# A change to a kernel

A Trainium2 kernel in raw Bass for eight cores. Each change is traced through the code before it is run; then its result is given, and at the end why.

## The inputs

From the reference program:

~~~python
kernel_name = 'mk_seq_preln_d4_jaxref_r8_8fc7a2'
~~~

The reference program's inputs, by name, type and shape, before any split over the cores:

~~~text
L0_attn_x: float32 [4, 512, 128]
L0_attn_g1: float32 [128]
L0_attn_b1: float32 [128]
L0_attn_Wqkv_a: float32 [128, 384]
L0_attn_bqkv_a: float32 [384]
L0_attn_Wp_a: float32 [128, 128]
L0_attn_bp_a: float32 [128]
L0_attn_Wqkv_s: float32 [128, 384]
L0_attn_bqkv_s: float32 [384]
L0_attn_Wo_s: float32 [128, 128]
L0_attn_bo_s: float32 [128]
L0_attn_Wo: float32 [128, 128]
L0_attn_bo: float32 [128]
L0_attn_gm: float32 [128]
L0_attn_bm: float32 [128]
L0_attn_W1: float32 [128, 512]
L0_attn_b1m: float32 [512]
L0_attn_W2: float32 [512, 128]
L0_attn_b2m: float32 [128]
L0_ffn_gate_w: float32 [8, 128]
L0_ffn_experts_gate_up: float32 [8, 352, 128]
L0_ffn_experts_down: float32 [8, 128, 176]
L0_ffn_shared_gate_w: float32 [352, 128]
L0_ffn_shared_up_w: float32 [352, 128]
L0_ffn_shared_down_w: float32 [128, 352]
L0_ffn_shared_expert_gate_w: float32 [1, 128]
L1_attn_ln_g: float32 [128]
L1_attn_ln_b: float32 [128]
L1_attn_qkv_w: float32 [384, 128]
L1_attn_qkv_b: float32 [384]
L1_attn_gate_w: float32 [128, 128]
L1_attn_gate_b: float32 [128]
L1_attn_proj_w: float32 [128, 128]
L1_attn_proj_b: float32 [128]
L1_ffn_gate_w: float32 [16, 128]
L1_ffn_gate_bias: float32 [16]
L1_ffn_Wg: float32 [16, 64, 128]
L1_ffn_Wu: float32 [16, 64, 128]
L1_ffn_Wd: float32 [16, 128, 64]
L1_ffn_Ws_g: float32 [128, 128]
L1_ffn_Ws_u: float32 [128, 128]
L1_ffn_Ws_d: float32 [128, 128]
L2_attn_ln_w: float32 [128]
L2_attn_ln_b: float32 [128]
L2_attn_Wi: float32 [64, 128]
L2_attn_bi: float32 [64]
L2_attn_Wf: float32 [64, 128]
L2_attn_bf: float32 [64]
L2_attn_Wz: float32 [64, 128]
L2_attn_bz: float32 [64]
L2_attn_Wo: float32 [64, 128]
L2_attn_bo: float32 [64]
L2_attn_Wp: float32 [128, 64]
L2_attn_bp: float32 [128]
L2_ffn_W_fc: float32 [512, 128]
L2_ffn_W_proj: float32 [128, 512]
L3_attn_wq: float32 [128, 128]
L3_attn_bq: float32 [128]
L3_attn_wk: float32 [128, 128]
L3_attn_bk: float32 [128]
L3_attn_wv: float32 [128, 128]
L3_attn_bv: float32 [128]
L3_attn_wo: float32 [128, 128]
L3_attn_bo: float32 [128]
L3_ffn_router_w: float32 [128, 8]
L3_ffn_router_b: float32 [8]
L3_ffn_w1: float32 [8, 128, 512]
L3_ffn_b1: float32 [8, 512]
L3_ffn_gate: float32 [8, 512]
L3_ffn_w2: float32 [8, 512, 128]
L3_ffn_b2: float32 [8, 128]
L3_ffn_sw1: float32 [128, 256]
L3_ffn_sb1: float32 [256]
L3_ffn_sgate: float32 [256]
L3_ffn_sw2: float32 [256, 128]
L3_ffn_sb2: float32 [128]
L3_ffn_shared_weight: float32 []
L3_ffn_ln_g: float32 [128]
L3_ffn_ln_b: float32 [128]
~~~

## The kernel

This version passes the check below. Parts that the changes do not touch are left out, as marked.

~~~python
from contextlib import ExitStack
import numpy as np
import concourse.bass as bass
from concourse import mybir
F32 = mybir.dt.float32
BF16 = mybir.dt.bfloat16
ALU = mybir.AluOpType
ACT = mybir.ActivationFunctionType
AX = mybir.AxisListType
P = 128
B, L, D, H = 4, 512, 128, 16
CORES = 8
CORES_PER_SEQ = CORES // B
E = D // H
NT = L // P
HALVES = 2
TPH = NT // HALVES
HALF = L // HALVES
OWN = L // CORES_PER_SEQ
OWN_TILES = OWN // P
VW = 32
GROUPS = H // 4
SCALE = float(E) ** -0.5
# ... lines 24 to 30 left out
def stacked_rows(g):
    first = 64 * (g // 4) + g % 4
    return slice(first, first + 4 * E, 4)
MOE = {"L0": dict(blocks=14, experts=8, table=9, topk=2),
# ... lines 35 to 86 left out
    nothing = np.full((P, P), NEG)
# ... lines 88 to 102 left out
def lay_out(x):
# ... lines 104 to 185 left out
    down = padded(np.concatenate([g["L0_ffn_experts_down"].transpose(1, 0, 2).reshape(D, -1),
# ... lines 187 to 190 left out
    down = np.concatenate([g["L1_ffn_Wd"].transpose(1, 0, 2).reshape(D, -1), g["L1_ffn_Ws_d"]], 1)
# ... lines 192 to 208 left out
    for core in range(CORES):
# ... lines 210 to 222 left out
def program(nc, T, at, shapes):
    with ExitStack() as ctx:
# ... lines 225 to 232 left out
        def S(name):
            if name in ONCE:
                return ONCE[name]
            if name not in phase["sems"]:
                phase["sems"][name] = phase["open"].enter_context(nc.semaphore(name.replace(".", "_")))
            return phase["sems"][name]
# ... lines 239 to 241 left out
        def end_phase(last=False):
# ... lines 243 to 250 left out
        PS = ctx.enter_context(nc.psum_tensor("PS", [P, 8, 512], F32))
        X = sb("X", [P, NT, D])
# ... lines 253 to 256 left out
        AT = sb("AT", [P, L])
        XS, OUT, QN = A2[:, 0:OWN_TILES, :], A2[:, OWN_TILES:, :], AT[:, 0:OWN]
        NTT = sb("NTT", [P, L])
        T0 = sb("T0", [P, L])
# ... lines 261 to 272 left out
        PR = sb("PR", [P, 8, 512])
# ... lines 274 to 278 left out
        N_INTO, N_DOWN = ({n: shapes[kind + n][1] for n in MOE} for kind in ("in", "down"))
        EARLY = sb("EARLY", [P, N_INTO["L0"] + N_DOWN["L0"]])
        assert N_DOWN["L3"] <= N_INTO["L0"] + N_DOWN["L0"]
        INTO = {"L0": EARLY[:, 0:N_INTO["L0"]], "L1": sb("into_L1", [P, N_INTO["L1"]]),
                "L3": sb("into_L3", [P, N_INTO["L3"]])}
        DOWN = {"L0": EARLY[:, N_INTO["L0"]:], "L1": sb("down_L1", [P, N_DOWN["L1"]]), "L3": EARLY[:, 0:N_DOWN["L3"]]}
# ... lines 285 to 316 left out
        def cf(name, a=0, b=None):
            o, n, r = at["cf"][name]
            return CF[:, o + a:o + (n if b is None else b)]
# ... lines 320 to 322 left out
        def row(name):
            o, n, r = at["rows"][name]
            return ROWS[0:1, o:o + n]
        def row_by(name, n):
            return row(name).unsqueeze(1).to_broadcast([1, n, P])
        def half(h):
            return slice(HALF * h, HALF * (h + 1))
        def tile(t):
            return slice(P * t, P * (t + 1))
        def bank(i):
            return PS[:, i, :]
        def hbank(i):
            return PS[:, i, 0:HALF]
# ... lines 336 to 359 left out
        def half_tiles(nt, hf):
            return range(nt // HALVES * hf, nt // HALVES * (hf + 1))
# ... lines 362 to 365 left out
        def vector_norm(v, k, link, before=None):
            src, nt, _ = NORMS[k]
            for hf in range(HALVES):
# ... lines 369 to 376 left out
                ts = slice(nt // HALVES * hf, nt // HALVES * (hf + 1))
# ... lines 378 to 383 left out
            for pos, which in enumerate(RSTDS[k]):
                dst = A2 if which == "second" else tok(T1) if k == "n0m" else A
                rstd = 5 if which == "second" else 1
                for hf in range(HALVES):
                    v.wait_ge(S("norm_rstd"), RSTD_AT[k] + len(RSTDS[k]) * hf + pos + 1)
                    for t in half_tiles(nt, hf):
                        v.tensor_scalar(dst[:, t, :], src[:, t, :], moments[:, t, 0:1], small[:, rstd, t:t + 1],
                                        ALU.subtract, ALU.mult).then_inc(S(k + "_" + which), 1)
        def gpsimd_norm(g, k):
            nt, n = NORMS[k][1], len(RSTDS[k])
            for hf in range(HALVES):
                ts = slice(nt // HALVES * hf, nt // HALVES * (hf + 1))
                g.wait_ge(S("norm_var"), RSTD_AT[k] + n * (hf + 1))
                if n == 1:
                    var, factor = (0, 1) if RSTDS[k] == ("first",) else (4, 5)
                    i = g.tensor_tensor(small[:, factor, ts], small[:, var, ts], small[:, 7, ts], ALU.pow)
                else:
# ... lines 401 to 408 stand in the diff
                pe.matmul(bank(b), cb("ident"), cb("mask_k"), start=True, stop=True, skip_group_check=True)
# ... lines 410 to 416 stand in the diff
                for hf in range(HALVES):
                    pe.wait_ge(S(k + ("_second" if src is A2 else "_first")), nt // HALVES * (hf + 1))
# ... lines 419 to 424 stand in the diff
            _, nt, results = NORMS[k]
            for s, (_, dst, affine) in enumerate(results):
                for hf in range(HALVES):
# ... lines 428 to 432 left out
                    else:
                        i = act.activation(dst[:, cols], turned, ACT.Identity, bias=affine[1], scale=affine[0])
# ... lines 435 to 444 left out
        def tensor_values(pe, a, hf):
            if a == "s":
                pe.wait_ge(S("a.v_in"), hf + 1)
            pe.matmul(hbank(4 + hf), row("ones"), row_by(a + "_bv", TPH), start=True, stop=True,
                      skip_group_check=True)
# ... lines 450 to 453 left out
        def tensor_qkv(pe, a):
# ... lines 455 to 462 left out
            if a == "l":
                for hf in range(HALVES):
                    wait_norm(pe, "n1", hf + 1)
# ... lines 466 to 478 left out
                    last = pe.matmul(PS[:, 6 + hf, t:t + 1], T2[:, tile(TPH * hf + t)], cf("ones"),
                                     start=(t == 0), stop=True, skip_group_check=True)
# ... lines 481 to 515 left out
        def scalar_qk(act, a):
# ... lines 517 to 522 left out
            def made(hf):
                for i in makes(a, hf):
                    n = count(a, hf, i)
                    dst, e, src = (T0, T1)[i][:, half(hf)], (T2, T3)[i][:, half(hf)], hbank(2 * i + hf)
                    bias = w(lay, a + ("_bq", "_bk")[i])
# ... lines 528 to 536 left out
            def made_s(i):
                act.wait_ge(S("a.p2"), both("a", 1))
                act.wait_ge(S("s.qk"), i + 1)
                if i == 0:
                    act.wait_ge(S("s.bias"), 1)
                bias, scale = (vec[:, 2:3], SCALE) if i == 0 else (w(lay, "s_bk"), 1.0)
# ... lines 543 to 554 left out
            elif a == "s":
                for i in range(2):
                    made_s(i)
            else:
# ... lines 559 to 565 stand in the diff
            return QM[:, TPH * hf:TPH * (hf + 1), j, :]
        def only(j):
            return cf("one_of_four", j, j + 1)
        def second_parts(act, a, hf):
# ... lines 570 to 585 left out
        def gpsimd_parts(g, chain, step):
# ... lines 587 to 594 left out
            else:
                hf, first = divmod(2 * (step - 4), 4)
# ... lines 597 to 602 left out
        def vector_qk(v, a, link):
            lay = LAYER[a]
            if a == "s":
                v.tensor_scalar(vec[:, 2:3], w("L0", "s_bq"), SCALE, None, ALU.mult).then_inc(S("s.bias"), 1)
# ... lines 607 to 611 left out
            def gated(hf):
                hs, ts = half(hf), slice(TPH * hf, TPH * (hf + 1))
                v.wait_ge(S("l.gate_mean"), hf + 1)
                link(v.tensor_scalar(GM[:, ts], PS[:, 6 + hf, 0:TPH], EPS, None, ALU.add))
                v.reciprocal(GM[:, ts], GM[:, ts]).then_inc(S("l.gate_inverse"), 1)
                v.wait_ge(S("l.gate_row"), hf + 1)
                link(v.tensor_tensor(T3[:, hs], hbank(6 + hf), T2[:, hs], ALU.mult))
                for i, (dst, bias) in enumerate(((T0, "_bq"), (T1, "_bk"))):
                    v.wait_ge(S("l.qk"), count(a, hf, i))
                    v.scalar_tensor_tensor(out=dst[:, hs], in0=hbank(2 * i + hf), scalar=w(lay, a + bias),
                                           in1=T3[:, hs], op0=ALU.add, op1=ALU.mult).then_inc(S("l.z"), 1)
# ... lines 623 to 652 left out
        def stack(eng, a, by, stages=range(4)):
            if a == "a" and by != "ACT":
                eng.wait_ge(S("zero_a"), 2)
            for stage, g in ISSUED[a][by]:
                if stage not in stages:
                    continue
                hf, part = STAGES[a][stage]
                c, heads = half(hf), slice(HPH * part, HPH * (part + 1))
                of = slice(HPH * E * part, HPH * E * (part + 1))
                q, k = Q_PARTS[g], K_PARTS[g]
                for n in sorted({q, k} if a != "f" or hf else {k}):
                    eng.wait_ge(S(a + f".p{n}"), both(a, hf))
                to = QK[a][stacked_rows(g), heads, :, c]
                parts = all_parts(a)[of, q:3 + k + 1:3 + k - q, c]
                if a == "f" and hf == 0:
                    to, parts = KS[a][stacked_rows(g), heads, c], parts_of(a, 1, k)[of, c]
                eng.dma_start(to, parts).then_inc(S(a + f".stacked{hf}{part}_{by}"), 16)
# ... lines 670 to 675 left out
        STEPS, UNITS = 8, 4
# ... lines 677 to 679 left out
        LEAD, TURN = {"a": 10, "f": 11}, {"a": 3, "f": 2}
# ... lines 681 to 686 left out
        def score_1(pe, a, n):
            step, u = divmod(n, UNITS)
            t, first = place(a, step)
# ... lines 690 to 692 left out
            if a == "a":
                lo = 1 if t == 0 else 0
                for j in range(2):
                    h = first + 2 * u + j
                    last = pe.matmul(PS[:, b, 256 * j + 128 * lo:256 * (j + 1)], QS[a][:, h, tile(t)],
                                     KS[a][:, h, P * (t - 1 + lo):P * (t + 1)], start=True, stop=True,
                                     skip_group_check=True)
# ... lines 700 to 749 left out
        def sync_max(sp, a, which=range(STEPS)):
            for step in which:
                t, first = place(a, step)
                sp.wait_ge(S(a + ".m_rows"), step + 1)
                sp.dma_start(QS[a][M_ROW:M_ROW + 3, first:first + HEADS[a], query_tile(a, t)], MR[0:3 * HEADS[a], :]
                             ).then_inc(S(a + ".m_in"), 16)
        def score_2(pe, a, n):
            step, u = divmod(n, UNITS)
            t, first = place(a, step)
# ... lines 759 to 763 left out
            if a == "a":
                pe.matmul(bank(b), cb("ident"), cb("mask_k0" if t == 0 else "mask_k"), start=True, stop=True,
                          skip_group_check=True)
# ... lines 767 to 804 left out
        def copy_out(act, a, o):
# ... lines 806 to 811 left out
            else:
                t, first = place(a, o)
                i = act.activation(BIG[:, first // 4, tile(t)], PS[:, 5 + o % 2, 0:P], ACT.Copy)
            i.then_inc(S(a + ".out"), 1)
        def steps(a):
            for s in range(-LEAD[a], ALL_UNITS):
                one = s + LEAD[a]
                turn = one // UNITS - 1 if one % UNITS == TURN[a] and one >= UNITS and one // UNITS <= STEPS else None
                if a == "a" and one // UNITS == 1:
                    turn = 0 if one == UNITS else None
                yield s, (one if one < ALL_UNITS else None), turn
        def tensor_softmax(pe, a):
# ... lines 824 to 827 left out
            keep_warm(pe, a + ".s1", 3)
            if a == "f":
                pe.wait_ge(S("m_zero"), 1)
            for s, one, turn in steps(a):
                if s == 0:
                    pe.wait_ge(S(a + ".v_in"), HALVES)
                    if a == "a":
# ... lines 835 to 846 stand in the diff
                    tensor_values(pe, "s", 0)
                if turn is not None and (a == "f" or turn):
                    turn_max(pe, a, turn)
# ... lines 850 to 859 left out
            values(pe, a, ALL_UNITS // PER[a] - 1)
        def scalar_softmax(act, a):
            every = 4 * PER[a]
# ... lines 863 to 868 stand in the diff
                        copy_out(act, a, s // every - 1)
            copy_out(act, a, ALL_UNITS // every - 1)
        def vector_softmax(v, a, link):
# ... lines 872 to 879 left out
        def k_turned(a, hf):
            first = HALF * hf if a == "s" else 0
# ... lines 882 to 895 left out
                last = pe.transpose(k_turned(a, hf)[:, tile(t)], T1[:, tile(TPH * hf + t)], cf("ident"))
# ... lines 897 to 930 left out
        def tensor_linear(pe, a):
# ... lines 932 to 957 left out
            for n in range(NT):
                if a == "s" and n == 1:
                    pe.wait_ge(S("a.ot"), 3)
# ... lines 961 to 967 left out
                    for i in range(GROUPS * (n + 1), GROUPS * (n + 2)):
                        tensor_linear_products(pe, a, i)
                if n == 0 and a == "l":
# ... lines 971 to 976 stand in the diff
            pe.matmul(PS[:, 6, half(hf)], w("L0", "Wp_a"), OT[:, half(hf)], start=True, stop=True
                      ).then_inc(S("a.proj"), 1)
        def vector_k_turned(v, a, hf):
            v.wait_ge(S(a + ".k_turned"), hf + 1)
            v.tensor_copy(T2[:, half(hf)], k_turned(a, hf)).then_inc(S(a + ".k_in"), 1)
        def vector_linear(v, a, link):
            mask = cf("causal").unsqueeze(1).to_broadcast([P, 4, P])
# ... lines 984 to 1038 left out
        GATHERS = {"a": ((0, 1, 0, 2), (7, 5, 2, 1), (3, 3, 3, 1)),
# ... lines 1040 to 1044 left out
        def gather_columns(a, step):
            first, n = GATHERS[a][step][2:]
# ... lines 1047 to 1053 left out
        def tensor_gather(pe, a, step):
            first, n = GATHERS[a][step][2:]
# ... lines 1056 to 1082 left out
        def tensor_bias(pe, bias, hf, nt=NT):
            per = nt // HALVES
            pe.matmul(PS[:, 4 + hf, 0:P * per], row("ones"), row_by(bias, per), start=True, stop=True,
                      skip_group_check=True)
        def tensor_back(pe, name, bias, lhs, rhs, depth=1, ready=None, nt=NT, late=(), early=False):
# ... lines 1088 to 1092 left out
            for hf in range(HALVES):
# ... lines 1094 to 1097 left out
                for t in range(per):
                    for k in range(depth):
                        last = pe.matmul(PS[:, 4 + hf, tile(t)], lhs(k, per * hf + t), rhs(k),
                                         start=(not bias and t == 0 and k == 0), stop=True,
                                         skip_group_check=True)
                last.then_inc(S(name), 1)
        def vector_back(v, name, dst, other, link, hf, nt=NT):
            per = nt // HALVES
            v.wait_ge(S(name), hf + 1)
            ts = slice(per * hf, per * (hf + 1))
# ... lines 1108 to 1110 left out
        TILES = {"L0": NT, "L1": NT, "L3": OWN_TILES}
        Y_BANK = 6
        def gate_block(m, b):
            return INTO[m][:, 2 * P * b:2 * P * b + P]
        def up_block(m, b):
            return INTO[m][:, 2 * P * b + P:2 * P * (b + 1)]
# ... lines 1117 to 1127 left out
        def turn_weights(pe, m, b):
            pe.wait_ge(S(m + ".cp"), 1)
            out = bank(b).bitcast(BF16)
            for t in range(TILES[m]):
                last = pe.transpose(out[0:3 * MOE[m]["table"], tile(t)], parts_by_tile(m)[:, t, :], cb("ident"))
            last.then_inc(S(m + ".ct_turned"), 1)
        def copy_weights(act, m, b):
            t3, n = 3 * MOE[m]["table"], P * TILES[m]
            act.wait_ge(S(m + ".ct_turned"), 1)
            act.activation(CT[0:t3, 0:n], bank(b).bitcast(BF16)[0:t3, 0:n], ACT.Copy).then_inc(S(m + ".ct_in"), 1)
# ... lines 1138 to 1145 stand in the diff
            return PR[:, 2 + b % 2, :]
        def GATED(b):
            home, i = divmod(b % GATED_SLOTS, 4)
            return (PR[:, 4 + i, :], BIG[:, i, :], QM[:, i, :, :].rearrange("p j q -> p (j q)"))[home]
        def tensor_experts(pe, m):
# ... lines 1151 to 1166 stand in the diff
                pe.matmul(weight_bank(m, b), HOT[m][:, tile(b)], CT[0:t3, :], start=True, stop=True
                          ).then_inc(S(m + ".weights"), 1)
# ... lines 1169 to 1191 stand in the diff
                if b >= 2:
                    act.wait_ge(S(m + ".gated"), b - 1)
                act.activation(SILU(b), bank(2 * (b % 2)), ACT.Silu).then_inc(S(m + ".silu"), 1)
            for b in range(AHEAD[m] - 1):
                silu(b)
            copy_weights(act, m, 4)
            for b in range(AHEAD[m] - 1, MOE[m]["blocks"]):
                silu(b)
            scalar_copy_y(act, m)
        def gated(v, m, b):
            v.wait_ge(S(m + ".silu"), b + 1)
            v.wait_ge(S(m + ".gate_up"), 2 * b + 2)
            if b >= GATED_SLOTS:
                v.wait_ge(S(m + ".hid"), b - GATED_SLOTS + 1)
            v.tensor_tensor(GATED(b), SILU(b), bank(2 * (b % 2) + 1), ALU.mult).then_inc(S(m + ".gated"), 1)
        def vector_experts(v, m):
            blocks = MOE[m]["blocks"]
            def hidden(b):
                v.wait_ge(S(m + ".gated"), b + 1)
                v.wait_ge(S(m + ".weights"), b + 1)
                if b >= 2:
# ... lines 1213 to 1221 stand in the diff
                    hidden(b)
# ... lines 1223 to 1244 stand in the diff
        FRONT = (0, 1, 2, 7)
        def tensor_experts_3(pe):
            t3, E1 = 3 * MOE["L3"]["table"], MOE["L3"]["table"]
            tensor_router(pe, "L3")
            pe.wait_ge(S("experts_L3"), 3 * 16)
            def products(p):
                if p == 3:
                    pe.wait_ge(S("L3.lg"), 1)
                elif p >= 4:
                    pe.wait_ge(S("L3.gelu"), 2 * (p - 3))
                for i in range(2):
                    last = pe.matmul(PS[:, FRONT[p % 4], OWN * i:OWN * (i + 1)], INTO["L3"][:, tile(2 * p + i)],
                                     AT[:, 0:OWN], start=True, stop=True, skip_group_check=True)
                last.then_inc(S("L3.front"), 1)
            def weights(e):
                if e >= 2:
                    pe.wait_ge(S("L3.hid"), PAIRS_PER_EXPERT * (e - 1))
                pe.matmul(PS[:, 3 + e % 2, 0:OWN], HOT["L3"][:, tile(e)], CT[0:t3, 0:OWN], start=True, stop=True
                          ).then_inc(S("L3.weights"), 1)
            def down(p):
                pe.wait_ge(S("L3.hid"), p + 1)
# ... lines 1266 to 1273 stand in the diff
            for t in range(OWN_TILES):
                last = pe.transpose(PS[0:E1, 5, tile(t)], CW[:, t, 0:E1], cf("ident"))
            last.then_inc(S("L3.c_turned"), 1)
            products(5)
            pe.wait_ge(S("L3.ct_in"), 1)
            weights(0)
            weights(1)
# ... lines 1281 to 1293 stand in the diff
            def gelu(p):
                if p >= 4:
                    act.wait_ge(S("L3.hid"), p - 3)
                act.wait_ge(S("L3.front"), p + 1)
                for i in range(2):
                    n = 2 * p + i
                    act.activation(PR[:, p % 4, OWN * i:OWN * (i + 1)], PS[:, FRONT[p % 4], OWN * i:OWN * (i + 1)],
                                   ACT.Gelu, bias=b1g[:, n:n + 1], scale=w("L3", "gate", n, n + 1)
# ... lines 1302 to 1306 left out
            act.activation(C32[0:E1, :], PS[0:E1, 5, 0:OWN], ACT.Copy).then_inc(S("L3.c_in"), 1)
# ... lines 1308 to 1310 left out
        def vector_experts_3(v):
            for p in range(PAIRS):
                e = p // PAIRS_PER_EXPERT
                v.wait_ge(S("L3.gelu"), 2 * (p + 1))
                v.wait_ge(S("L3.weights"), e + 1)
                if p >= 4:
                    v.wait_ge(S("L3.down"), p - 3)
                v.tensor_tensor(PR[:, 4 + p % 4, :].rearrange("p (i q) -> p i q", i=2),
                                PR[:, p % 4, :].rearrange("p (i q) -> p i q", i=2),
                                PS[:, 3 + e % 2, 0:OWN].unsqueeze(1).to_broadcast([P, 2, OWN]), ALU.mult
                                ).then_inc(S("L3.hid"), 1)
        def vector_last_norm(v):
            y = PS[:, 4:4 + OWN_TILES, 0:D]
            scaled = T1[:, 0:OWN].rearrange("p (t d) -> p t d", t=OWN_TILES)
            for t in range(OWN_TILES):
                v.wait_ge(S("L3.y_turned"), t + 1)
# ... lines 1327 to 1338 left out
        def rank_of(v, link, s, n, k, before, out, scratch, scratch2, halfway):
            G = s.shape[1]
# ... lines 1341 to 1343 left out
            bf = before.rearrange("p (i j) -> p i j", i=n).unsqueeze(1).to_broadcast(whole)
            s1 = scratch[:, 0:G * n * n].rearrange("p (g i j) -> p g i j", g=G, i=n)
# ... lines 1346 to 1396 left out
                link(v.tensor_tensor(sfc, sc, w("L1", "router1_b").unsqueeze(1).to_broadcast([P, nt, 16]), ALU.add))
# ... lines 1398 to 1460 left out
        def scalar_route(act, m):
            lg, sc, _, tmp = route_views(m)
            act.wait_ge(S(m + ".lg"), 1)
            act.activation(sc, tmp, ACT.Sigmoid if m == "L1" else ACT.Exp).then_inc(S(m + ".sg"), 1)
            if m == "L0":
                act.activation(small[:, 6, :], lg[:, :, 8], ACT.Exp, scale=-1.0).then_inc(S("L0.sw"), 1)
# ... lines 1467 to 1473 stand in the diff
        CELL, CELL_TANH = T0[0:N, :], T1[0:N, :]
        WALL_FIRST = at["L0"]["first"][0]
        CF_FIRST = at["cf"]["causal"][0]
        block = begin_phase()
        @block.sync
        def _(sp):
            sp.dma_start(flat(X), T["x"]).then_inc(S("x_in"), 16)
            sp.dma_start(WALL["L0"][:, 0:WALL_FIRST], T["wL0"][:, 0:WALL_FIRST]).then_inc(S("wall_L0_first"), 16)
            sp.dma_start(CB[:, :], T["cb"]).then_inc(S("cb_in"), 16)
            sp.dma_start(CF[:, CF_FIRST:], T["cf"][:, CF_FIRST:]).then_inc(S("cf_in"), 16)
            sp.dma_start(WALL["L0"][:, WALL_FIRST:], T["wL0"][:, WALL_FIRST:]).then_inc(S("wall_L0"), 16)
# ... lines 1485 to 1494 stand in the diff
            def bring_first(m):
                g.dma_start(INTO[m][:, :], T["in" + m]).then_inc(S("experts_" + m), 16)
                g.dma_start(HOT[m][:, :], T["hot" + m]).then_inc(S("experts_" + m), 16)
            def bring_down(m):
                g.dma_start(DOWN[m][:, :], T["down" + m]).then_inc(S("experts_" + m), 16)
# ... lines 1500 to 1510 left out
            g.wait_ge(S("a.m_in"), 16 * STEPS)
# ... lines 1512 to 1524 left out
            g.wait_ge(S("norm_rstd"), RSTD_AT["n1"])
# ... lines 1526 to 1530 left out
            g.wait_ge(S("L0.down"), MOE["L0"]["blocks"])
            bring_down("L3")
            g.wait_ge(S("norm_rstd"), RSTD_AT["n1f"])
# ... lines 1534 to 1541 left out
            g.wait_ge(S("L1.cp"), 1)
            g.tensor_tensor(flat(X), flat(X), flat(A), ALU.add).then_inc(S("x_plus_norm"), 1)
        @block.scalar
        def _(act):
            link = Link(act, S("scalar_chain"))
            act.dma_start(CF[:, 0:CF_FIRST], T["cf"][:, 0:CF_FIRST]).then_inc(S("ident_in"), 16)
# ... lines 1548 to 1551 left out
            act.activation(words("a", 1), small[:, 7, 0:1].unsqueeze(2).to_broadcast([P, H, HALF]), ACT.Copy, scale=0.0
                           ).then_inc(S("zero_a"), 1)
            act.wait_ge(S("wall_L0_first"), 16)
            scalar_norm(act, "n0")
# ... lines 1556 to 1561 stand in the diff
            scalar_norm(act, "n0m")
            for n in range(8):
                hf, m = divmod(n, 4)
                act.wait_ge(S("mlp.up"), n + 1)
                act.activation(BIG[:, m, half(hf)], hbank(m), ACT.Gelu, bias=w("L0", "b1m", m, m + 1)
                               ).then_inc(S("mlp.gelu"), 1)
            scalar_ready(link, ACT.Exp)
            scalar_norm(act, "n0f")
# ... lines 1570 to 1581 left out
        def _(v):
# ... lines 1583 to 1594 left out
            v.tensor_copy(T2[:, :], bank(K_TURNED["s"][0])).then_inc(S("s.k_in"), HALVES)
# ... lines 1596 to 1600 left out
                v.scalar_tensor_tensor(out=flat(A2)[:, half(hf)], in0=hbank((1, 7)[hf]), scalar=w("L0", "bo_s"),
                                       in1=flat(A2)[:, half(hf)], op0=ALU.add, op1=ALU.add
                                       ).then_inc(S("s.sum"), 1)
# ... lines 1604 to 1619 left out
        def _(pe):
# ... lines 1621 to 1625 left out
            def mlp_bias():
                pe.wait_ge(S("norm_stats"), TILES_AT["n0m"] + TPH + 1)
# ... lines 1628 to 1646 left out
            tensor_back(pe, "mixed", "bo", lambda k, t: flat(A2)[:, tile(t)], lambda k: w("L0", "Wo"),
                        ready=lambda hf: pe.wait_ge(S("s.sum"), hf + 1), early=True)
            tensor_norm(pe, "n0m", mlp_bias)
            for n in range(8):
                hf, m = divmod(n, 4)
                if n < 2:
                    wait_norm(pe, "n0m", n + 1)
# ... lines 1654 to 1657 left out
            tensor_back(pe, "mlp.back", "b2m", lambda k, t: BIG[:, k, tile(t)],
                        lambda k: w("L0", "W2", P * k, P * (k + 1)), depth=4,
                        ready=lambda hf: pe.wait_ge(S("mlp.gelu"), 4 * (hf + 1)), early=True)
            tensor_norm(pe, "n0f")
            tensor_experts(pe, "L0")
            tensor_norm(pe, "n1")
            tensor_qkv(pe, "l")
            tensor_linear_start(pe, "l")
            tensor_linear(pe, "l")
            tensor_back(pe, "l.back", "proj_b", lambda k, t: OT[:, tile(t)], lambda k: w("L1", "proj_w"),
# ... lines 1668 to 1673 stand in the diff
        @block.sync
        def _(sp):
            stack(sp, "f", "SP")
            sync_max(sp, "f")
            for t in range(OWN_TILES):
                sp.wait_ge(S("x_final"), t + 1)
                sp.dma_start(T["out"][:, tile(t)], OUT[:, t, :]).then_inc(S("out_done"), 16)
            sp.wait_ge(S("out_done"), 16 * OWN_TILES)
        @block.gpsimd
        def _(g):
# ... lines 1684 to 1687 left out
            g.tensor_tensor(b1g[:, :], w("L3", "b1"), w("L3", "gate"), ALU.mult).then_inc(S("L3.b1g"), 1)
            for step in range(SPIKE_STEPS):
                n = HALVES * step + 1
                g.wait_ge(S("spk.step"), n + 1)
                if step >= 2:
                    g.wait_ge(S("spk.counted"), n - 3)
                g.tensor_scalar(SPIKES(n), (T0, T1)[step % 2][:, half(1)], -1.0, None, ALU.is_lt
                                ).then_inc(S("spk.spiked_too"), 1)
# ... lines 1696 to 1700 left out
            g.tensor_scalar(flat(XO), flat(X)[:, half(0)], OWN_IN[:, 0:1], None, ALU.mult).then_inc(S("own_parts"), 1)
            g.tensor_scalar(XS.rearrange("p t d -> p (t d)"), flat(X)[:, half(1)], OWN_IN[:, 1:2], None, ALU.mult).then_inc(S("own_parts"), 1)
# ... lines 1703 to 1711 left out
        def _(act):
# ... lines 1713 to 1733 left out
            for step in range(SPIKE_STEPS):
# ... lines 1735 to 1739 left out
                act.activation(sign, (T0, T1)[step % 2][:, half(0)], ACT.Sign, scale=-0.5,
                               bias=small[:, 7, 0:1]).then_inc(S("spk.sign"), 1)
# ... lines 1742 to 1754 left out
        def _(v):
# ... lines 1756 to 1779 left out
            for n in range(8):
                v.wait_ge(S("spk.relu"), n + 1)
                v.scalar_tensor_tensor(out=BIG[:, n % 4, half(n // 4)], in0=hbank(n % 4), scalar=0.0,
                                       in1=PR[:, n % 4, 0:HALF], op0=ALU.max, op1=ALU.mult).then_inc(S("spk.h"), 1)
            def membrane(hf, step):
                return (T0, T1)[step % 2][:, half(hf)]
            for hf in range(HALVES):
                v.wait_ge(S("spk.back"), hf + 1)
                v.tensor_scalar(membrane(hf, 0), hbank(4 + hf), -1.0, None, ALU.mult).then_inc(S("spk.step"), 1)
            for step in range(1, SPIKE_STEPS):
                for hf in range(HALVES):
                    v.wait_ge(S("spk.step"), HALVES * (step - 1) + hf + 1)
                    v.scalar_tensor_tensor(out=T3[:, half(hf)], in0=membrane(hf, step - 1), scalar=0.9,
                                           in1=hbank(4 + hf), op0=ALU.mult, op1=ALU.subtract
                                           ).then_inc(S("spk.decay"), 1)
                for hf in range(HALVES):
                    v.wait_ge(S("spk.decay"), HALVES * (step - 1) + hf + 1)
                    if step >= 2:
                        v.wait_ge(S(("spk.sign", "spk.spiked_too")[hf]), step - 1)
                    v.scalar_tensor_tensor(out=membrane(hf, step), in0=membrane(hf, step - 1), scalar=-1.0,
                                           in1=T3[:, half(hf)], op0=ALU.is_lt, op1=ALU.add
                                           ).then_inc(S("spk.step"), 1)
            def spikes(hf):
                v.wait_ge(S("spk.counted"), HALVES * (SPIKE_STEPS - 1) + hf + 1)
                ts = slice(TPH * hf, TPH * (hf + 1))
# ... lines 1805 to 1810 left out
            vector_norm(v, "n3", link, spikes)
# ... lines 1812 to 1814 left out
            vector_norm(v, "n3f", link, lambda hf: (hf and vector_gather(v, "f", 1, link),
                                                    vector_back(v, "f.back", XO, XO, link, hf, OWN_TILES)))
            vector_route(v, "L3", link)
            link(v.tensor_tensor(XO[:, :, :], XO[:, :, :],
                                 w("L3", "ln_b3").unsqueeze(1).to_broadcast([P, OWN_TILES, D]), ALU.add))
            vector_experts_3(v)
# ... lines 1821 to 1829 stand in the diff
                pe.matmul(PS[0:N, GATE_BANKS[i], :], w("L2", m), NTT[:, :], start=(i >= 2), stop=True,
# ... lines 1831 to 1837 stand in the diff
            for n in range(8):
                hf, m = divmod(n, 4)
                if n < 2:
                    wait_norm(pe, "n2f", n + 1)
                if n >= 4:
                    pe.wait_ge(S("spk.h"), n - 3)
                pe.matmul(hbank(n % 4), w("L2", "W_fc", P * m, P * (m + 1)), AT[:, half(hf)],
                          start=True, stop=True).then_inc(S("spk.up"), 1)
            tensor_back(pe, "spk.back", None, lambda k, t: BIG[:, k, tile(t)],
                        lambda k: w("L2", "W_proj", P * k, P * (k + 1)), depth=4,
                        ready=lambda hf: pe.wait_ge(S("spk.h"), 4 * (hf + 1)))
            for n in range(HALVES * SPIKE_STEPS):
                keep_warm(pe, "spk", 3)
                pe.wait_ge(S(("spk.spiked", "spk.spiked_too")[n % HALVES]), n // HALVES + 1)
                pe.matmul(hbank(6 + n % HALVES), cb("ident"), SPIKES(n), start=(n < HALVES), stop=True,
                          skip_group_check=True).then_inc(S("spk.counted"), 1)
            tensor_norm(pe, "n3")
# ... lines 1855 to 1866 left out
            tensor_norm(pe, "n3f")
            tensor_experts_3(pe)
        end_phase(last=True)
# ... lines 1870 to 1883 left out
~~~

## The check

Each version is built for the chip and then run in the instruction-level simulator with its race detector on. The run must end, and the outputs must be finite and agree with the reference within bounds. A version can fail by a data race, a semaphore race, a deadlock, NaN or inf, wrong values, a read of memory that it has not written, or a refusal by the build. The simulator fills memory that was never written with NaN and refuses most reads of bytes that still belong to an earlier tile.

## Change 1, to the kernel above

~~~diff
--- before.py
+++ after.py
@@ -401,8 +401,8 @@
                     i = g.tensor_tensor(small[:, 1:6:4, ts], small[:, 0:5:4, ts],
                                         small[:, 7, ts].unsqueeze(1).to_broadcast([P, 2, nt // HALVES]), ALU.pow)
                 i.then_inc(S("norm_rstd"), n)
-        WARM = {"x": 8, "n0m": 7, "n0f": 9, "n1": 13, "n1f": 10, "n2": 9, "last": 6, "n2f": 12, "n3": 12, "n3f": 9, "a.s1": 2, "f.s1": 16,
-                "lead": 1, "s.ot": 4, "l.ot": 4, "f.ot": 2, "l.turn": 8, "g.back": 22, "spk": 2,
+        WARM = {"x": 8, "n0m": 7, "n0f": 9, "n1": 13, "n1f": 10, "n2": 9, "last": 6, "tail": 4, "between": 2, "f.lead": 2, "n2f": 12, "n3": 12, "n3f": 5, "a.s1": 4, "f.s1": 20,
+                "lead": 1, "s.ot": 4, "l.ot": 4, "f.ot": 6, "l.turn": 8, "g.back": 22, "spk": 2,
                 "L3.ct": 1, "L3.weights": 3}
         def keep_warm(pe, what, b):
             for _ in range(WARM[what]):
@@ -410,7 +410,7 @@
         def tensor_norm(pe, k, between=None):
             _, nt, results = NORMS[k]
             if k in WARM:
-                keep_warm(pe, k, 3 if k == "n3" else 6)
+                keep_warm(pe, k, {"n3": 3, "n2": 7}.get(k, 6))
             if between:
                 between()
             for s, (src, _, affine) in enumerate(results):
@@ -419,6 +419,8 @@
                     for i, t in enumerate(half_tiles(nt, hf)):
                         last = pe.transpose(PS[:, 2 * s + hf, tile(i)], src[:, t, :], cf("ident"))
                     last.then_inc(S("norm_turned"), 1)
+                    if hf == 0 and k in ("n0f", "n1f", "n2f", "n3"):
+                        keep_warm(pe, "between", 3 if k == "n3" else 6)
         def scalar_ready(link, fn):
             link(link.eng.activation(vec[:, 1:2], small[:, 7, 0:1], fn))
         def scalar_norm(act, k):
@@ -559,7 +561,8 @@
                 for hf in range(HALVES):
                     made(hf)
                     second_parts(act, a, hf)
-                stack(act, a, "ACT")
+                if a == "f":
+                    stack(act, a, "ACT")
         def queries(hf):
             return tok(T0)[:, TPH * hf:TPH * (hf + 1), :]
         def spread_queries(hf, j):
@@ -835,12 +838,13 @@
                         pe.wait_ge(S("s.v_in"), HALVES)
                 if a == "a" and turn == 0:
                     pe.wait_ge(S("s.relu"), 2)
+                    keep_warm(pe, "between", 3)
                     turn_max(pe, a, turn)
                 if one in HEADS_COME[a]:
                     for stage in HEADS_COME[a][one]:
                         wait_stacked(pe, a, stage)
                 if s < 0:
-                    keep_warm(pe, "lead", 3)
+                    keep_warm(pe, "lead" if a == "a" else "f.lead", 3)
                 if one is not None:
                     score_1(pe, a, one)
                 if a == "a" and one == UNITS - 1:
@@ -863,6 +867,8 @@
             for s, _, turn in steps(a):
                 if turn is not None:
                     copy_max(act, a, turn)
+                    if a == "a" and turn == 0:
+                        stack(act, a, "ACT", range(3, 4))
                 if s >= 0:
                     exp_2(act, a, s)
                     if s % every == PER[a] + 1 and s >= every:
@@ -971,6 +977,7 @@
                     tensor_turn_k(pe, a, 1)
                 if n == 0 and a == "s":
                     tensor_proj(pe, 1)
+            keep_warm(pe, "tail", 0)
             tensor_gather(pe, a, NT - 1)
         def tensor_proj(pe, hf):
             wait_ot(pe, "a", hf)
@@ -1138,8 +1145,11 @@
         AHEAD = {"L0": 6, "L1": 9}
         GATED_SLOTS = 12
         WEIGHT_BANKS = {"L0": (4, 7), "L1": (4, 7, 0, 1)}
+        LAST_WEIGHTS = {"L0": {10: 0, 11: 1, 12: 4, 13: 7}, "L1": {}}
         def weight_bank(m, b):
-            return bank(WEIGHT_BANKS[m][b % len(WEIGHT_BANKS[m])])
+            return bank(LAST_WEIGHTS[m].get(b, WEIGHT_BANKS[m][b % len(WEIGHT_BANKS[m])]))
+        BY_TOKEN = 2
+        TOKEN_BANKS = (5, 2)
         def HID(b):
             return PR[:, b % 2, :]
         def SILU(b):
@@ -1151,16 +1161,22 @@
             blocks, t3 = MOE[m]["blocks"], 3 * MOE[m]["table"]
             tensor_router(pe, m)
             pe.wait_ge(S("experts_" + m), 3 * 16)
-            def products(b):
-                s = b % 2
+            def gate_product(b):
                 if b >= 2:
                     pe.wait_ge(S(m + ".gated"), b - 1)
-                pe.matmul(bank(2 * s), gate_block(m, b), AT[:, :], start=True, stop=True
+                pe.matmul(bank(2 * (b % 2)), gate_block(m, b), AT[:, :], start=True, stop=True
                           ).then_inc(S(m + ".gate_up"), 1)
-                pe.matmul(bank(2 * s + 1), up_block(m, b), AT[:, :], start=True, stop=True
+            def up_product(b):
+                pe.matmul(bank(2 * (b % 2) + 1), up_block(m, b), AT[:, :], start=True, stop=True
                           ).then_inc(S(m + ".gate_up"), 1)
+            def products(b):
+                gate_product(b)
+                up_product(b)
             def weights(b):
-                if b >= spare:
+                if b in LAST_WEIGHTS[m]:
+                    pe.wait_ge(S(m + ".gated"), blocks - 1)
+                    pe.wait_ge(S(m + ".hid"), blocks - 4)
+                elif b >= spare:
                     pe.wait_ge(S(m + ".hid"), b - spare + 1)
                 elif b >= 2:
                     pe.wait_ge(S(m + ".gated"), blocks)
@@ -1169,23 +1185,50 @@
             def down(b):
                 pe.wait_ge(S(m + ".hid"), b + 1)
                 pe.matmul(bank(Y_BANK), DOWN[m][:, tile(b)], HID(b), start=(b == 0),
-                          stop=(b == blocks - 1)).then_inc(S(m + ".down"), 1)
+                          stop=(b == blocks - BY_TOKEN - 1)).then_inc(S(m + ".down"), 1)
+            def last_down(hf):
+                for b in range(blocks - BY_TOKEN, blocks):
+                    pe.wait_ge(S(m + ".hid"), b + 1)
+                    if hf and b == blocks - BY_TOKEN:
+                        pe.wait_ge(S(m + ".gated"), blocks)
+                    for i, t in enumerate(half_tiles(NT, hf)):
+                        last = pe.matmul(PS[:, TOKEN_BANKS[hf], tile(i)], HID(b)[:, tile(t)], DOWN[m][:, tile(b)],
+                                         start=(b == blocks - BY_TOKEN and i == 0), stop=True, skip_group_check=True)
+                    if hf == HALVES - 1:
+                        last.then_inc(S(m + ".down"), 1)
             ahead, spare = AHEAD[m], len(WEIGHT_BANKS[m])
             for b in range(ahead - 1):
                 products(b)
             turn_weights(pe, m, 4)
-            products(ahead - 1)
+            gate_product(ahead - 1)
             pe.wait_ge(S(m + ".ct_in"), 1)
-            for b in range(spare):
-                weights(b)
-            for first in range(0, blocks, 2):
-                for b in range(first, min(first + 2, blocks)):
+            weights(0)
+            weights(1)
+            up_product(ahead - 1)
+            early = sorted(LAST_WEIGHTS[m])
+            for first in range(0, blocks - BY_TOKEN, 2):
+                for b in range(first, min(first + 2, blocks - BY_TOKEN)):
                     down(b)
+                    if b == 0:
+                        for other in range(2, spare):
+                            weights(other)
                 for b in range(first + spare, min(first + spare + 2, blocks)):
-                    weights(b)
+                    if b not in early:
+                        weights(b)
                 for b in range(first + ahead, min(first + ahead + 2, blocks)):
                     products(b)
-            tensor_turn_y(pe, m)
+                    if b == blocks - 1:
+                        for late in early:
+                            weights(late)
+            for hf in range(HALVES):
+                last_down(hf)
+                add_y(pe, m, hf)
+        def add_y(pe, m, hf):
+            pe.wait_ge(S(m + ".y"), hf + 1)
+            for i, t in enumerate(half_tiles(NT, hf)):
+                last = pe.matmul(PS[:, TOKEN_BANKS[hf], tile(i)], T0[:, tile(t)], cf("ident"), start=False, stop=True,
+                                 skip_group_check=True)
+            last.then_inc(S(m + ".y_turned"), 1)
         def scalar_experts(act, m):
             def silu(b):
                 act.wait_ge(S(m + ".gate_up"), 2 * b + 1)
@@ -1213,9 +1256,10 @@
                     v.wait_ge(S(m + ".down"), b - 1)
                 v.tensor_tensor(HID(b), GATED(b), weight_bank(m, b), ALU.mult).then_inc(S(m + ".hid"), 1)
             done = GATED_IN_ROUTE[m]
-            for b in range(done, AHEAD[m]):
+            for b in range(done, AHEAD[m] - 1):
                 gated(v, m, b)
             hidden(0)
+            gated(v, m, AHEAD[m] - 1)
             hidden(1)
             for first in range(0, blocks, 2):
                 for b in range(first + 2, min(first + 4, blocks)):
@@ -1223,22 +1267,16 @@
                 for b in range(first + AHEAD[m], min(first + AHEAD[m] + 2, blocks)):
                     gated(v, m, b)
         def scalar_copy_y(act, m):
-            act.wait_ge(S(m + ".down"), PAIRS if m == "L3" else MOE[m]["blocks"])
+            act.wait_ge(S(m + ".down"), PAIRS - 1 if m == "L3" else MOE[m]["blocks"] - BY_TOKEN)
             for hf in range(HALVES):
                 cols = half_of(TILES[m], hf)
                 act.activation(T0[:, cols], bank(Y_BANK)[:, cols], ACT.Copy).then_inc(S(m + ".y"), 1)
-        def tensor_turn_y(pe, m):
-            for hf in range(HALVES):
-                pe.wait_ge(S(m + ".y"), hf + 1)
-                for i, t in enumerate(half_tiles(TILES[m], hf)):
-                    last = pe.transpose(PS[:, 4 + hf, tile(i)], T0[:, tile(t)], cf("ident"))
-                last.then_inc(S(m + ".y_turned"), 1)
         def vector_add_experts(v, m, link, hf):
             v.wait_ge(S(m + ".y_turned"), hf + 1)
             if m == "L1":
                 v.wait_ge(S("x_plus_norm"), 1)
             ts = slice(TPH * hf, TPH * (hf + 1))
-            link(v.tensor_tensor(X[:, ts, :], X[:, ts, :], hbank(4 + hf).rearrange(
+            link(v.tensor_tensor(X[:, ts, :], X[:, ts, :], hbank(TOKEN_BANKS[hf]).rearrange(
                 "p (t d) -> p t d", t=TPH), ALU.add))
         PAIRS = MOE["L3"]["blocks"] // 2
         PAIRS_PER_EXPERT = L3_PER_EXPERT // 2
@@ -1266,8 +1304,17 @@
                 for i in range(2):
                     last = pe.matmul(PS[:, Y_BANK, 0:OWN], DOWN["L3"][:, tile(2 * p + i)],
                                      PR[:, 4 + p % 4, OWN * i:OWN * (i + 1)], start=False,
-                                     stop=(p == PAIRS - 1 and i == 1))
+                                     stop=(p == PAIRS - 2 and i == 1))
                 last.then_inc(S("L3.down"), 1)
+            def last_down(t):
+                p = PAIRS - 1
+                pe.wait_ge(S("L3.hid"), p + 1)
+                for i in range(2):
+                    pe.matmul(PS[:, 4 + t, 0:D], PR[:, 4 + p % 4, OWN * i + P * t:OWN * i + P * (t + 1)],
+                              DOWN["L3"][:, tile(2 * p + i)], start=(i == 0), stop=True, skip_group_check=True)
+                pe.wait_ge(S("L3.y"), t + 1)
+                pe.matmul(PS[:, 4 + t, 0:D], T0[:, tile(t)], cf("ident"), start=False, stop=True,
+                          skip_group_check=True).then_inc(S("L3.y_turned"), 1)
             for p in range(5):
                 products(p)
             turn_weights(pe, "L3", 3)
@@ -1281,13 +1328,14 @@
             pe.wait_ge(S("L3.c_in"), 1)
             pe.matmul(PS[:, Y_BANK, 0:OWN], w("L3", "b2"), C32[0:E1, :], start=True, stop=False)
             products(6)
-            for p in range(PAIRS):
+            for p in range(PAIRS - 1):
                 down(p)
                 if p + 7 < PAIRS:
                     products(p + 7)
                 if p % PAIRS_PER_EXPERT == 1 and p // PAIRS_PER_EXPERT + 2 < E1:
                     weights(p // PAIRS_PER_EXPERT + 2)
-            tensor_turn_y(pe, "L3")
+            for t in range(OWN_TILES):
+                last_down(t)
         def scalar_experts_3(act):
             E1 = MOE["L3"]["table"]
             act.wait_ge(S("L3.b1g"), 1)
@@ -1467,7 +1515,7 @@
         def SPIKES(n):
             return PR[:, 6 + n % 2, :].bitcast(BF16)[:, HALF * (n // 2 % 2):HALF * (n // 2 % 2 + 1)]
         N = 64
-        GATE_BANKS = (2, 3, 7, 0)
+        GATE_BANKS = (3, 6, 7, 0)
         LOG_IN, LOG_KEEP, IN_GATE, KEEP_GATE = (t[0:N, :] for t in (T0, T1, T2, T3))
         STABLE = big[0:N, 0:L + 1]
         Z_IN, Z_OUT = big[0:N, 2 * L:3 * L], big[0:N, 3 * L:4 * L]
@@ -1485,10 +1533,12 @@
             sp.wait_ge(S("zero_a"), 2)
             sp.dma_start(KS["a"][M_ROW:M_ROW + 3, :, :], T["ones_rows"].rearrange("p (h t) -> p h t", h=H)
                          ).then_inc(S("ones_in"), 16)
-            stack(sp, "a", "SP", range(3))
+            stack(sp, "a", "SP", range(2))
             sync_max(sp, "a", range(1))
+            stack(sp, "a", "SP", range(2, 3))
+            sync_max(sp, "a", range(1, 2))
             stack(sp, "a", "SP", range(3, 4))
-            sync_max(sp, "a", range(1, STEPS))
+            sync_max(sp, "a", range(2, STEPS))
         @block.gpsimd
         def _(g):
             chain = Link(g, S("gpsimd_chain"))
@@ -1556,6 +1606,7 @@
             scalar_qk(act, "a")
             act.wait_ge(S("wall_L0"), 16)
             scalar_qk(act, "s")
+            stack(act, "a", "ACT", range(2, 3))
             scalar_softmax(act, "a")
             scalar_linear(act, "s")
             scalar_ready(link, ACT.Gelu)
@@ -1668,6 +1719,9 @@
                         ready=lambda hf: (hf and keep_warm(pe, "l.ot", 0), wait_ot(pe, "l", hf)), late=(1,))
             tensor_norm(pe, "n1f")
             tensor_experts(pe, "L1")
+            for i, bias in enumerate(("bi", "bf")):
+                pe.matmul(PS[0:N, GATE_BANKS[i], :], row(bias), row_by("ones", NT), start=True, stop=True,
+                          skip_group_check=True)
             keep_warm(pe, "last", 7)
         end_phase()
         block = begin_phase()
@@ -1821,9 +1875,6 @@
             vector_last_norm(v)
         @block.tensor
         def _(pe):
-            for i, bias in enumerate(("bi", "bf")):
-                pe.matmul(PS[0:N, GATE_BANKS[i], :], row(bias), row_by("ones", NT), start=True, stop=True,
-                          skip_group_check=True)
             tensor_norm(pe, "n2")
             wait_norm(pe, "n2", 2)
             for i, m in enumerate(("Wi", "Wf", "Wz", "Wo")):
@@ -1831,7 +1882,7 @@
                           skip_group_check=True).then_inc(S("g.proj"), 1)
             for hf in range(HALVES):
                 tensor_bias(pe, "bp", hf)
-            keep_warm(pe, "g.back", 6)
+            keep_warm(pe, "g.back", 2)
             tensor_back(pe, "g.back", "bp", lambda k, t: OT[0:N, tile(t)], lambda k: w("L2", "Wp"),
                         ready=lambda hf: pe.wait_ge(S("g.h"), hf + 1), early=True)
             tensor_norm(pe, "n2f")
~~~

### Trace

1. Hunks, in order.
   - `WARM`: counts change; keys "tail", "between" and "f.lead" are new.
   - `tensor_norm`: the n2 warm goes to bank 7, and a "between" warm (bank 6, or 3 for n3) follows half 0.
   - `scalar_qk`: the ACT stack is kept only for f.
   - `tensor_softmax`: an extra warm into bank 3, and the f lead count.
   - `scalar_softmax`: ACT stage 3 stack at turn 0.
   - `tensor_linear`: "tail" warm into bank 0.
   - L0/L1 experts: `LAST_WEIGHTS`, `BY_TOKEN`, banks (5, 2), split products, `last_down`, `add_y`; vector order; y copy threshold; add reads banks 5 and 2.
   - L3: the last pair goes by token into banks 4 and 5.
   - `GATE_BANKS` becomes (3,6,7,0). SP stages are reordered, and ACT stage 2 comes after `scalar_qk(act,"s")`. Gate biases move to the end of phase one. The g.back warm goes to bank 2.

2. L0 start on PE: blocks 14, ahead 6, spare 2. `products(0..4)` run, then `turn_weights` into bank 4. `gate_product(5)` waits gated 4, then `ct_in`, `weights(0)` bank 4, `weights(1)` bank 7, `up_product(5)` bank 3. The gate wait covers bank 3 too, since block 3 is gated. Does the vector order deadlock? It gates up to block 4, then `hidden(0)` needs weights 1, which needs `ct_in`. ACT copies after `silu(4)`, which needs gated 3. `gated(5)` then needs gate_up 12, which PE issues without a further wait. It closes. `done` cannot exceed 5: PE computes block 5 only after `turn_weights`, which waits for `cp` from the route.

3. L0 middle trip, first=6. `down(6)` and `down(7)` need hid 8. `weights(8)` and `weights(9)` follow, then `products(12)` (gated 11) and `products(13)` (gated 12). Then late weights 10 to 13 wait gated 13 and hid 10. Vector runs hidden 8 and 9 (down 7 and 8, weights 9 and 10, all met) before `gated(12)`. So both waits can be met.
   - Banks: 0 and 1 held block 12, covered by gated 13 and its silu. Banks 4 and 7 held weights 8 and 9, covered by hid 10.
   - Block 13 sits in banks 2 and 3. Issue order 10, 11, 12, 13 matches the count used by `hidden`, and `weight_bank` gives the vector the same banks.

4. L0 end. The loop reaches `down(11)`, count 12, with `stop` at b=11. `hidden(12)` needs down 11 and `hidden(13)` needs down 12; both are given. `last_down(0)` waits hid 13 and 14. Operand check: `HID(b)[:, tile(t)]` is hidden by token, `DOWN` tile is hidden by D, so the result is token by D. Only the first matmul has start; it clears the bank's bits, tile 1 overwrites, and b=13 accumulates, as the Trainium skill's PSUM page states.
   `add_y` adds T0 transposed by the identity with start=False, so blocks 0..11 are added once. Half 1 uses bank 2 after gated 14. The `down` increments come only on half 1, twice, total 14. Pool's `g.wait_ge(S("L0.down"), MOE["L0"]["blocks"])` therefore starts overwriting EARLY only after the final read.

5. Is the early y copy a hazard? ACT waits down 12, then reads bank 6 while PE writes bank 5 or 2. No PE write to bank 6 occurs until `add_y` has waited y 2. T0 has no printed reader in the experts section. Closed on the printed lines.

6. L1. Is blocks 9? `weights(2)` waited for gated equal to blocks before the old loop, with ahead 9, so all products precede it: at most 9. With 9, `products(0..7)` come first, then gate 8, weights 0 and 1, up 8, `down(0)`, then weights 2 and 3 wait gated 9. Vector does `hidden(0)`, `gated(8)`: fine. Later weights 4, 5 wait hid 1, 2; 6, 7 wait 3, 4; 8 waits 5. `down(6)` is the last feature-major one, count 7; ACT waits 7; `hidden(8)` needs down 7. Good. Bank 2 last held product 7, gated.

7. The add reads `hbank(TOKEN_BANKS[hf])`, the banks written. In `vector_norm`, the add for both halves precedes the normalised outputs, so the n1 transposes cannot overwrite bank 2 before its read.

8. Gate biases. Bank 3 last held L1's block 7, gated; bank 6 was read by the y copy, which `add_y` waited for. `keep_warm(pe,"last",7)` and the n2 warm go to bank 7, whose gate matmul has start=True. n2 has no "between", and its old biases in banks 2 and 3 mean that it turns only into 0 and 1. So the biases survive, and gates 0 and 1 add to them. ROWS was already read by earlier bias matmuls. The g.back warm in bank 2 avoids banks 3 and 6; the last printed reader of bank 2 is the L1 add. The n2f warm into bank 6 comes after `g.h` 2, which depends on the gates.

9. The "between" warms touch 6, the same bank as each norm's own warm, and for n3 bank 3, leaving spike counts in 6 and 7. A possible second result of n3 writes bank 3 afterwards with a transpose. The softmax warm uses bank 3, as the lead warm at the same s<0 does.

10. Stack order. Are ACT's stages 0 and 1 lost? `ISSUED` is left out. ACT skips the `zero_a` wait and has itself zeroed only `words("a", 1)`; this does not prove that it handles only half 1.
   SP now issues stage 2 after m_rows 1 and stage 3 after m_rows 2. Turn 0 is at one=4, turn 1 at one=11. The old SP already put stage 3 behind m_rows 1. `HEADS_COME` is left out; with eight steps of four units and four stages each covering two steps, stages 2 and 3 would be needed about one=16 and later. m_rows 2 needs score_2 at s=0, which needs only m_in 16, and `sync_max(0)` precedes stage 2. No cycle shows.
   Stage 3 sources are read later than before; whether anything overwrites them is not printed.

11. "tail" writes bank 0 before `tensor_gather(pe, a, NT - 1)`, for s and l. The banks of the linear products are left out. In l, `keep_warm(pe, "l.ot", 0)` already writes bank 0 just after that gather, so bank 0 does not hold gather output there. Whether the vector may still read bank 0 for n=3 cannot be settled here.

12. L3. `down` covers PAIRS-1 pairs, stop at PAIRS-2, ACT waits PAIRS-1. Last `hid` needs down PAIRS-4. `last_down(t)` waits all hid, so bank 4's weights are read; bank 5's turn was read before `c_in`. Slice `OWN * i + P * t` is token tile t of block i; i=0 starts, i=1 and T0 accumulate. `vector_last_norm` reads banks 4 and 5 after `y_turned`. The removed `tensor_turn_y` has no remaining printed caller.

13. Forecast: counts, banks and accumulation close in the three expert layers. The riskiest new access is `weights(10)` into bank 0, closed by `pe.wait_ge(S(m + ".gated"), blocks - 1)`. What remains is the bank 0 tail warm and the later stage sources, both in left-out lines. A pass is expected; a data race would be the likeliest failure.

Verdict before the run: it passes the check (chance of passing: 77 in 100).

### Result

The version passed the check. It also gave the right result on a Trainium2 chip.

## Why change 1 passed

A near version failed with a data race:

~~~text
PsumBankConflict: PSUM bank conflict (core 0): DVE READ(PS) and the earlier PE WRITE(PS) both use PSUM bank 2, partitions 0-31, and nothing orders them: the earlier instruction is PE instruction #956 and engine DVE is only synchronized with PE instructions through #955.
Prior Instruction I-2787 :  PE Matmult out=[dt.float32@PS_set+1024:[[4096, 64], [1, 512]]] in=[dt.float32@ROWS_set+1280:[[1408, 1], [0, 4], [1, 128]], dt.float32@ROWS_set+768:[[1408, 1], [1, 64]]] start_tensor_calc=True stop_tensor_calc=True tile_size=(32, 64) tile_position=(0, 0) 
[cut]
~~~

From that version to this one:

~~~diff
--- before.py
+++ after.py
@@ -411,5 +411,5 @@
             _, nt, results = NORMS[k]
             if k in WARM:
-                keep_warm(pe, k, 3 if k == "n3" else 6)
+                keep_warm(pe, k, {"n3": 3, "n2": 7}.get(k, 6))
             if between:
                 between()
@@ -1516,5 +1516,5 @@
             return PR[:, 6 + n % 2, :].bitcast(BF16)[:, HALF * (n // 2 % 2):HALF * (n // 2 % 2 + 1)]
         N = 64
-        GATE_BANKS = (2, 3, 7, 0)
+        GATE_BANKS = (3, 6, 7, 0)
         LOG_IN, LOG_KEEP, IN_GATE, KEEP_GATE = (t[0:N, :] for t in (T0, T1, T2, T3))
         STABLE = big[0:N, 0:L + 1]
@@ -1883,5 +1883,5 @@
             for hf in range(HALVES):
                 tensor_bias(pe, "bp", hf)
-            keep_warm(pe, "g.back", 6)
+            keep_warm(pe, "g.back", 2)
             tensor_back(pe, "g.back", "bp", lambda k, t: OT[0:N, tile(t)], lambda k: w("L2", "Wp"),
                         ready=lambda hf: pe.wait_ge(S("g.h"), hf + 1), early=True)
~~~

The riskiest move puts the two gate-bias matmuls before `end_phase()`, directly behind `tensor_experts(pe, "L1")`. Nothing then makes PE wait for the vector engine's add from `hbank(TOKEN_BANKS[hf])`, which reads bank 2 for half 1.

`GATE_BANKS = (3, 6, 7, 0)` keeps it right. Bank 3's L1 contents are read before `last_down(1)` passes `pe.wait_ge(S(m + ".gated"), blocks)`. Bank 6's reader is the ACT copy, and `add_y` waits for `.y` 2.

The near version kept `(2, 3, 7, 0)`. Its message shows a 64-partition, 512-column PE write at `PS_set+1024`, which is 2 × 512 and so bank 2. Its operands come from ROWS, so it is the `bi` matmul. DVE is synchronized through #955, and #956 is the bias. In the printed code the last `add_y` matmul, which raises `.y_turned` to 2, comes directly before the `bi` matmul. The DVE read of bank 2 that waits for that count is the add of half 1.

The deciding rule is in the message and on the skill's PSUM page: two engines may not use one bank and quadrant unordered. In the kernel before the change, `end_phase()` stood between, and the add read banks 4 and 5.

The other two differing lines follow from it: a warm into bank 6 before the gate products could destroy the `bf` bias, and the later one could meet gate reads (neither run).

The trace in hindsight. The forecast was right. Step 8 decided it: it gives bank 3's and bank 6's last readers and the waits that cover them, and moves both warms off bank 6. It does not say that the biases lost the phase boundary, nor that bank 2 would have raced. Step 13 ranks `weights(10)` as riskiest instead; that access is also ordered.

One sentence of step 5 is false as written: `T0` does have a printed reader in the experts section, because `add_y` reads `T0[:, tile(t)]`. That read waits for `.y`, so the conclusion of step 5 stands. Step 6 assumed nine L1 blocks. Step 7 leaned on left-out lines of `vector_norm`, step 10 on unseen `ISSUED` and `HEADS_COME`, and step 11 on the unseen banks of the linear products. The pass settles the doubts of steps 10 and 11 for the simulator: the stage order does not deadlock and the "tail" warm into bank 0 does not race. The right result on the chip is separate evidence.

To carry over. When a PE write is moved ahead of a phase boundary, find the last reader of its PSUM bank on every other engine and the wait that orders it, including banks that the same change gave a new reader. Then check that warm-up matmuls avoid the bank that now holds live data.
